# A change to a kernel

A Trainium2 kernel in raw Bass for eight cores. Each change is traced through the code before it is run; then its result is given, and at the end why.

## The inputs

From the reference program:

~~~python
kernel_name = 'mk_seq_postln_d1_jaxref_1024_66a343'
def setup_inputs(seed: int = 0):
    np.random.seed(seed)
    _w = jnp.asarray
    def _L0_attn_setup():
        import jax, jax.numpy as jnp
        import numpy as np
        B, N, D, H, BS = (4, 4096, 1024, 16, 64)
        key = jax.random.key(seed)
        ks = jax.random.split(key, 5)
        s = 0.02
        w = lambda k: jax.random.normal(k, (D, D), dtype=jnp.float32) * s
        return {'x': jax.random.normal(ks[0], (B, N, D), dtype=jnp.float32), 'Wq': w(ks[1]), 'bq': jnp.zeros((D,), jnp.float32), 'Wk': w(ks[2]), 'bk': jnp.zeros((D,), jnp.float32), 'Wv': w(ks[3]), 'bv': jnp.zeros((D,), jnp.float32), 'Wo': w(ks[4]), 'bo': jnp.zeros((D,), jnp.float32), 'global_indices': jnp.array([0, N // BS - 1], dtype=jnp.int32)}
    _L0_attn_in = _L0_attn_setup()
    def _L0_ffn_setup():
        import jax, jax.numpy as jnp
        import numpy as np
        B, S, D, H, E, K = (4, 2048, 1024, 4096, 4, 2)
        key = jax.random.key(seed)
        ks = jax.random.split(key, 7)
        s1 = 1.0 / np.sqrt(D)
        s2 = 1.0 / np.sqrt(H)
        return {'x': jax.random.normal(ks[0], (B, S, D), jnp.float32), 'w1': jax.random.uniform(ks[1], (E, D, H), jnp.float32, -s1, s1), 'b1': jax.random.uniform(ks[2], (E, H), jnp.float32, -s1, s1), 'w2': jax.random.uniform(ks[3], (E, H, D), jnp.float32, -s2, s2), 'b2': jax.random.uniform(ks[4], (E, D), jnp.float32, -s2, s2), 'wr': jax.random.uniform(ks[5], (D, E), jnp.float32, -s1, s1), 'br': jax.random.uniform(ks[6], (E,), jnp.float32, -s1, s1)}
    _L0_ffn_in = _L0_ffn_setup()
    _d = {
        "L0_attn_x": _L0_attn_in["x"],
        "L0_attn_Wq": _L0_attn_in["Wq"],
        "L0_attn_bq": _L0_attn_in["bq"],
        "L0_attn_Wk": _L0_attn_in["Wk"],
        "L0_attn_bk": _L0_attn_in["bk"],
        "L0_attn_Wv": _L0_attn_in["Wv"],
        "L0_attn_bv": _L0_attn_in["bv"],
        "L0_attn_Wo": _L0_attn_in["Wo"],
        "L0_attn_bo": _L0_attn_in["bo"],
        "L0_attn_global_indices": _L0_attn_in["global_indices"],
        "L0_ffn_w1": _L0_ffn_in["w1"],
        "L0_ffn_b1": _L0_ffn_in["b1"],
        "L0_ffn_w2": _L0_ffn_in["w2"],
        "L0_ffn_b2": _L0_ffn_in["b2"],
        "L0_ffn_wr": _L0_ffn_in["wr"],
        "L0_ffn_br": _L0_ffn_in["br"],
    }
    _x0 = _d["L0_attn_x"]
    _d["L0_attn_x"] = jax.random.normal(jax.random.fold_in(jax.random.key(seed), 1), (16, 2048, 1024), dtype=_x0.dtype)
    del _x0
    return _d
~~~

## The kernel

This version passes the check below. Parts that the changes do not touch are left out, as marked.

~~~python
from contextlib import ExitStack
import numpy as np
import concourse.bass as bass
import concourse.mybir as mybir
from concourse.bass_utils import run_bass_kernel_spmd
F32 = mybir.dt.float32
BF16 = mybir.dt.bfloat16
U32 = mybir.dt.uint32
AF = mybir.ActivationFunctionType
ALU = mybir.AluOpType
AX = mybir.AxisListType
N_CORES = 8
B_CORE = 2
SEQ = 2048
D = 1024
NH = 16
DH = 64
BS = 64
NB = SEQ // BS
E = 4
HID = 4096
TOK = B_CORE * SEQ
NPR = 8
NCH = SEQ // 128
NBLK = TOK // 128
TILE = 512
NFULL, NHALF = 14, 7
ORDER = ("F",) * NFULL + ("H",) * NHALF
NT = len(ORDER)
NQ = [4 if o == "F" else 2 for o in ORDER]
QC = [sum(NQ[:j]) for j in range(NT + 1)]
CS_HC = (1, 3, 4, 6, 7)
CAP = TOK
VT = 40
GROUPS = ((0, 8), (8, 8), (16, 8), (24, 6), (30, 2))
XLD = [(kind, NCH * b + c) for b in range(B_CORE) for kind in "wo" for c in range(NCH)]
XIDX = {key: i for i, key in enumerate(XLD)}
TRASH = 512
SEMS = (
    "const", "vi", "mqk", "cst_ld", "bo_ld", "bvb_ld", "wv_ld", "wo_ld", "wqk_ld0", "wqk_ld1",
    "xt_ld0", "xt_ld1", "xt_ld2", "xt_ld3", "bq8", "init_st", "wrb_ld", "rp_ld", "won_ld", "sm3", "wo_ps", "wow", "xws", "lg_ps", "lg_rd",
    "pp_ps0", "pp_ps1", "pp_ev0", "pp_ev1", "vg_cp", "g_cp", "gq_cp",
    "s_ps", "mx", "exp", "t_ps", "pt_ev", "pv_ps", "rz", "nrm", "ctx",
    "rmx", "rrz",
    "ct_ps", "ct_ev", "o_ps", "r_add", "bst", "agg", "lnv", "rstd", "nmr", "x1",
    "xr_ld0", "xr_ld1", "xr_ld2", "bo_s", "bo3", "cvt", "acc_st0", "acc_st1", "acc_st2", "xs_st0", "xs_st1",
    "rt", "rt_m", "rt_d", "rt_e", "rk_ps", "rt_i", "mc", "vt_st", "cn_ps", "idx", "cz",
    "cast0", "castr",
    "w1_ld0", "w1_ld1", "w1_ld2", "w1_ld3", "w1_ld4", "w1_ld5", "w1_ld6", "w1_ld7",
# ... lines 50 to 55 left out
def build_program(g_gather, g_keep):
    NK = len(g_keep)
    nc = bass.Bass("TRN2", target_bir_lowering=False)
    def hbm(name, shape, dt, kind="Internal"):
        return nc.dram_tensor(name, shape, dt, kind=kind).ap()
    IN = "ExternalInput"
# ... lines 62 to 87 left out
    S = {n: es.enter_context(nc.semaphore(n)) for n in SEMS}
    def sb(es_, name, shape, dtype):
        return es_.enter_context(nc.sbuf_tensor(name, shape, dtype))
    def psum(name, shape, dtype):
        return es.enter_context(nc.psum_tensor(name, shape, dtype))
# ... lines 93 to 120 left out
    wnew = sb(es, "wnew", [128, NT], U32)
    dum = sb(es, "dum", [1, 1], F32)
    tab = sb(es, "tab", [128, 2 * QC[NT]], U32)
    es_a = ExitStack()
# ... lines 125 to 128 left out
    V = sb(es_a, "V", [128, NCH * NH * 65], BF16)
    qT = [sb(es_a, f"qT{i}", [128, SEQ], BF16) for i in range(2)]
    wo = sb(es_a, "wo_sb", [128, 8 * D], BF16)
    ctx = sb(es_a, "ctx", [128, NCH * D], BF16)
    kTg = [sb(es_a, f"kTg{i}", [128, 128], BF16) for i in range(2)]
    qTg = [sb(es_a, f"qTg{i}", [128, 128], BF16) for i in range(2)]
# ... lines 135 to 150 left out
    with ExitStack() as e1:
        P = [sb(e1, f"P{i}", [128, 768], BF16) for i in range(3)]
        PT = [sb(e1, f"PT{i}", [128, 768], BF16) for i in range(2)]
        P_row = sb(e1, "P_row", [128, SEQ], BF16)
        PT_row = sb(e1, "PT_row", [128, SEQ], BF16)
        ntmp = [sb(e1, f"ntmp{i}", [128, 256], F32) for i in range(2)]
    es_a.close()
    wr_b = wv.bitcast(F32)
    won = ctx[:, 8 * D:16 * D]
    wrp = ctx.bitcast(F32)[:, 3584:3584 + 32]
    bop = ctx.bitcast(F32)[:, 3616:3624]
    sm = ctx.bitcast(F32)[:, 3624:3664]
    smr = ctx.bitcast(F32)[:, 3664:3704]
    sm3 = ctx[:, 7424:7544]
    wof = ctx.bitcast(F32)[:, 3800:3832]
    wor = ctx.bitcast(F32)[:, 3840:3872]
    vinit = junk.bitcast(U32)[:, 0:VT * 8]
    zrow = xb16[0]
    bo_b, bo_r = ctx.bitcast(F32)[:, 0:D], ctx.bitcast(F32)[:, D:2 * D]
    bo_p = [ctx[:, 4 * D:5 * D], ctx[:, 5 * D:6 * D], ctx[:, 6 * D:7 * D]]
    junkF = junk.bitcast(F32)
    es_f = ExitStack()
# ... lines 173 to 196 left out
    NPAIRS = NPR * B_CORE
    RANKS_AT = {}
    for g, (k0, nb) in enumerate(GROUPS):
        RANKS_AT.setdefault(min(k0 + nb, k0 - k0 % NCH + NCH - 1), []).append(g)
    def n_acc(i):
        return sum(1 for j in range(i % 3, i + 1, 3) if XLD[j][0] == "o")
    def next_rows(j, hf, q):
        n2 = NQ[j + 1] if j + 1 < NT else 0
        at = NQ[j] * hf + q
        return [q2 for q2 in range(n2) if max(0, 2 * NQ[j] - 1 - n2 + q2) == at]
    R1_STEP = {3: 0, 4: 1, 5: 2, 6: 3}
    R2_STEP = {7: 0, 8: 1, 9: 2, 10: 3}
    RT_STEP = {12: 0, 13: 1}
    RV_STEP = 15
    POS = {}
    nbank = [0, 0]
    def put(key, bank):
        POS[key] = (bank, nbank[bank])
        nbank[bank] += 1
    def kq_in_pair(n):
        return (n + 1) % NPR != 0
    def kq_part(n, c):
        m, s = (n + 1, c - 2) if c >= 2 else (n, c + 14)
        if m % NPR == 0 or m >= NPAIRS:
            return None
        return m, (s // 2) % 4, s // 8, s % 2
    def put_kq(n):
        for tt in range(4):
            put(("k", n, tt), 0)
            put(("q", n, tt), 1)
    def put_v(b):
        for c in range(NCH):
            put(("v", b, c, 0), 0)
            put(("v", b, c, 1), 1)
    put_kq(0)
    put_v(0)
    for n in range(NPAIRS):
        for c in range(NCH):
# ... lines 235 to 240 left out
            if NK and c in R2_STEP:
                put(("r2", n, 0, R2_STEP[c]), 1 if R2_STEP[c] < 3 else 0)
            if NK and c in RT_STEP:
                put(("rt", n, 0, RT_STEP[c]), 0)
# ... lines 245 to 257 left out
    def kq_col(t, which, dc):
        return wqk[t % 2][:, 1024 * which + 128 * dc:1024 * which + 128 * dc + 128]
    def vcol(c, h):
        return V[:, (NH * c + h) * 65:(NH * c + h) * 65 + 65]
    glob = set(g_keep)
    def plain_parts(c):
        keep = [g for g in (2 * c, 2 * c + 1) if g not in glob]
        if len(keep) == 2:
            return 0, 128
        if len(keep) == 0:
            return None
        return (0, 64) if keep[0] % 2 == 0 else (64, 128)
    def run_sync(sp):
        sp.dma_start(bqk[:, :], bqk_h).then_inc(S["cst_ld"], 16)
# ... lines 272 to 285 left out
        def load_x(i):
            if i >= 3:
                kind, k = XLD[i - 3]
                if kind == "w":
                    sp.wait_ge(S["xws"], E * (k + 1))
                else:
                    sp.wait_ge(S[f"acc_st{i % 3}"], 32 * n_acc(i - 3))
            k = XLD[i][1]
            sp.dma_start(xr[i % 3][:, :], x_h[128 * k:128 * k + 128, :]).then_inc(S[f"xr_ld{i % 3}"], 16)
# ... lines 295 to 313 left out
                    load_x(i + 3)
        sp.wait_ge(S["o_ps"], 2 * NBLK)
        sp.wait_ge(S["ct_ev"], NBLK)
        for i in range(3):
            sp.wait_ge(S[f"acc_st{i}"], 32 * n_acc(len(XLD) - 3 + (i - len(XLD)) % 3))
        for i in range(2):
            sp.wait_ge(S[f"xs_st{i}"], 16 * 16)
        sp.dma_start(b1a[:, :].rearrange("p (e k) -> p e k", k=32),
                     b1_h.rearrange("(e p) k -> p e k", p=128)).then_inc(S["b1a_ld"], 16)
        for i in range(32):
            e, k = i // 8, i % 8
            if i:
                sp.wait_ge(S["csm"], 8 * i)
            if i == 0:
                sp.wait_ge(S["cast0"], 16 * 16)
            if i == 8:
                sp.wait_ge(S["castr"], 48 * 16)
            sp.dma_start(w2c[:, :], w2s[k][128 * e:128 * e + 128, :]).then_inc(S["w2c_ld"], 16)
        sp.wait_ge(S["ft_ps"], QC[NT])
        sp.dma_start(b2sb, b2_h).then_inc(S["b2_ld"], 16)
        for i in range(4):
            sp.wait_ge(S[f"sc{i}"], 16 * len(range(i, 2 * QC[NT], 4)))
        sp.wait_ge(S["y_ps"], 2 * QC[NT])
        for g in range(8):
            for j in range(4):
                k = 4 * g + j
                for i in range(2):
                    sp.dma_start(tb[k][:, 512 * i:512 * i + 512],
                                 acc[i][128 * k:128 * k + 128, :]).then_inc(S[f"tl{g}"], 16)
        for k in range(NBLK):
            sp.wait_ge(S["t_y"], k + 1)
            sp.dma_start(y_h[128 * k:128 * k + 128, :], tb[k][:, :]).then_inc(S["y_st"], 16)
        sp.wait_ge(S["y_st"], 16 * NBLK)
    def run_gpsimd(gp):
        def load_wqk(n):
            if n >= 2:
                for w in range(2):
                    bank, m = POS[("kq"[w], n - 2, 3)]
                    gp.wait_ge(S[f"pp_ps{bank}"], m + 1)
            gp.dma_start(wqk[n % 2][:, :], wqk_h[n % NPR]).then_inc(S[f"wqk_ld{n % 2}"], 16)
        def load_xT(b):
            for t in range(4):
                gp.dma_start(xT[:, 4096 * t:4096 * t + 4096], xT_h[b][t]).then_inc(S[f"xt_ld{t}"], 16)
        load_wqk(0)
        load_xT(0)
        gp.dma_start(wv[:, :], wv_h).then_inc(S["wv_ld"], 16)
        gp.dma_start(bv_b[:, :], bv_h.partition_broadcast(128)).then_inc(S["bvb_ld"], 16)
        gp.memset(ones_bf[:, :], 1.0)
        gp.memset(ones32[:, :], 1.0)
        gp.memset(ident[:, :], 0.0)
        gp.memset(mq[:, :], 1.0)
        gp.memset(mk[:, :], -1e30)
        gp.memset(epsc[:, :], 1e-5)
        gp.memset(mcar[:, :], 0.0)
        gp.memset(mcar_bf[:, :], 0.0)
        for e in range(E):
            gp.memset(wts4[:, e:e + 1], float(E - e))
            gp.memset(ebase[:, e:e + 1], float(CAP * e))
        gp.memset(V[:, :].rearrange("p (c k) -> p c k", k=65)[:, :, 64:65], 1.0)
        gp.iota(k512[:, :], [[512, 8]], base=256, channel_multiplier=0, allow_small_or_imprecise_dtypes=True)
        gp.iota(iotu[:, 0:NFULL], [[2, NFULL]], base=0, channel_multiplier=0, allow_small_or_imprecise_dtypes=True)
        gp.iota(iotu[:, NFULL:NT], [[1, NHALF]], base=2 * NFULL, channel_multiplier=0,
                allow_small_or_imprecise_dtypes=True)
        for i, (d, de) in enumerate(((16, 1), (16, 1), (16, 1), (-48, -3), (16, 1), (16, 1), (16, 1), (16, 0))):
            gp.memset(bse[:, i:i + 1], float(d))
            gp.memset(bse[:, 8 + i:9 + i], float(de))
        gp.iota(iotp[:, :], [[0, 1]], base=0, channel_multiplier=1, allow_small_or_imprecise_dtypes=True)
        gp.iota(dd[:, :].rearrange("p (b k w) -> p b k w", k=2, w=2)[:, :, :, 0], [[128, NBLK], [0, 2]],
                base=0, channel_multiplier=1)
        gp.memset(zrow[:, :], 0.0)
        gp.memset(bo3[:, :], 0.0)
        gp.memset(vinit, 0).then_inc(S["vi"], 1)
        gp.wait_ge(S["vi"], 1)
        gp.iota(vinit.rearrange("p (t q w) -> p t q w", q=4, w=2)[:, :, :, 0], [[0, VT], [128, 4]],
                base=TOK, channel_multiplier=1).then_inc(S["vi"], 1)
        gp.affine_select(out=ident[:, :], in_=ident[:, :], compare_op=ALU.not_equal, fill=1.0,
                         base=0, pattern=[[-1, 128]], channel_multiplier=1)
        gp.affine_select(out=mq[:, :], in_=mq[:, :], compare_op=ALU.is_gt, fill=0.0,
                         base=1, pattern=[[1, 128]], channel_multiplier=-64).then_inc(S["mqk"], 1)
        gp.affine_select(out=mk[:, :], in_=mk[:, :], compare_op=ALU.is_gt, fill=0.0,
                         base=-191, pattern=[[1, 256]], channel_multiplier=192).then_inc(S["mqk"], 1)
        gp.wait_ge(S["mqk"], 2)
        gp.affine_select(out=mq[:, :], in_=mq[:, :], compare_op=ALU.is_gt, fill=0.0,
                         base=64, pattern=[[-1, 128]], channel_multiplier=64)
        gp.affine_select(out=mk[:, :], in_=mk[:, :], compare_op=ALU.is_gt, fill=0.0,
                         base=256, pattern=[[-1, 256]], channel_multiplier=-192)
        gp.affine_select(out=ltri[:, :], in_=ones_bf[:, :], compare_op=ALU.is_gt, fill=0.0,
                         base=0, pattern=[[1, 128]], channel_multiplier=-1).then_inc(S["const"], 1)
        jobs = [(w, s, k, e) for e in range(E) for k in range(8)
                for w, s in ((w1_h, w1s), (w2_h, w2s))]
        def cast(i):
            src, dst, k, e = jobs[i]
            gp.dma_start(dst[k][128 * e:128 * e + 128, :],
                         src[k][128 * e:128 * e + 128, :]).then_inc(S["cast0" if e == 0 else "castr"], 16)
        load_wqk(1)
        gp.dma_start(won, won_h).then_inc(S["won_ld"], 16)
        gp.dma_start(wo[:, :], wo_h).then_inc(S["wo_ld"], 16)
        for b in range(B_CORE):
            for pr in range(NPR):
                n = NPR * b + pr
                gp.wait_ge(S["s_ps"], 16 * n + 1)
                if n + 2 < NPAIRS:
                    load_wqk(n + 2)
                if pr == NPR - 1 and b + 1 < B_CORE:
                    bank, m = POS[("q", n, 3)]
                    gp.wait_ge(S[f"pp_ps{bank}"], m + 1)
                    load_xT(b + 1)
                    gp.wait_ge(S["xws"], E * NCH * (b + 1))
                    gp.dma_start(wv[:, :], wv_h).then_inc(S["wv_ld"], 16)
                for i in range(4):
                    cast(4 * n + i)
            for g, (k0, nb) in enumerate(GROUPS):
                if k0 // NCH == b:
                    gp.wait_ge(S["rt_i"], g + 1)
                    gp.wait_ge(S["init_st"], 64)
                    for j in range(2 * k0, 2 * (k0 + nb)):
                        gp.indirect_dma_start(vt, bass.IndirectOffsetOnAxis(ap=slot[:, j:j + 1], axis=0),
                                              dd[:, 2 * j:2 * j + 2], None).then_inc(S["vt_st"], 16)
        def load_tab(j):
            gp.indirect_dma_start(tab[:, 2 * QC[j]:2 * QC[j + 1]], None, vt8 if NQ[j] == 4 else vt4,
                                  bass.IndirectOffsetOnAxis(ap=vidx[:, j:j + 1], axis=0)).then_inc(S["tab_ld"], 16)
        def load_rows(j):
            gp.wait_ge(S["tab_ld"], 16 * (j + 1))
            if j:
                gp.wait_ge(S["ft_ps"], QC[j])
            for q in range(NQ[j]):
                t = 2 * (QC[j] + q)
                gp.indirect_dma_start(xg[:, D * q:D * q + D], None, xs,
                                      bass.IndirectOffsetOnAxis(ap=tab[:, t:t + 1], axis=0)
                                      ).then_inc(S["xg_ld"], 16)
        def load_b1(j):
            if j:
                gp.wait_ge(S["h_act"], 32 * (j - 1) + 1)
            gp.indirect_dma_start(b1g[j % 2][:, :], None, b1_h,
                                  bass.IndirectOffsetOnAxis(ap=widx[:, j:j + 1], axis=0)).then_inc(S["b1_ld"], 16)
        def load_w(dst, srcs, sem, k, j):
            gp.indirect_dma_start(dst[:, 4096 * k:4096 * k + 4096], None, srcs[k],
                                  bass.IndirectOffsetOnAxis(ap=wnew[:, j:j + 1], axis=0),
                                  bounds_check=last_w, oob_is_err=False).then_inc(S[f"{sem}{k}"], 16)
        last_w = gp.snap(gp.to_reg(128 * E - 1))
        gp.wait_ge(S["idx"], 1)
        gp.wait_ge(S["cast0"], 16 * 16)
        gp.wait_ge(S["castr"], 48 * 16)
        gp.wait_ge(S["o_ps"], 2 * NBLK)
        for i in range(3):
            gp.wait_ge(S[f"acc_st{i}"], 32 * n_acc(len(XLD) - 3 + (i - len(XLD)) % 3))
        for i in range(2):
            gp.wait_ge(S[f"xs_st{i}"], 16 * 16)
        load_w(w1sb, w1s, "w1_ld", 0, 0)
        gp.wait_ge(S["vt_st"], 16 * 64)
        load_tab(0)
        load_b1(0)
        load_rows(0)
        for k in range(1, 8):
            load_w(w1sb, w1s, "w1_ld", k, 0)
        for k in range(4):
            load_w(w2sb, w2s, "w2_ld", k, 0)
        for j in range(NT):
            if j:
                gp.wait_ge(S["y_ps"], 2 * QC[j])
            for k in range(4, 8):
                load_w(w2sb, w2s, "w2_ld", k, j)
            if j + 1 < NT:
                load_tab(j + 1)
                load_rows(j + 1)
                load_b1(j + 1)
                for k in range(8):
                    gp.wait_ge(S["h_ps"], 32 * j + 4 * k + 4)
                    load_w(w1sb, w1s, "w1_ld", k, j + 1)
            for hf in range(2):
                for q in range(NQ[j]):
                    s = 2 * QC[j] + NQ[j] * hf + q
                    gp.wait_ge(S["y_ev"], s + 1)
                    if s:
                        gp.wait_ge(S[f"sc{(s - 1) % 4}"], 16 * ((s - 1) // 4 + 1))
                    t = 2 * (QC[j] + q)
                    gp.indirect_dma_start(
                        acc[hf], bass.IndirectOffsetOnAxis(ap=tab[:, t:t + 1], axis=0),
                        ysb[s % 4][:, :], None, compute_op=ALU.add).then_inc(S[f"sc{s % 4}"], 16)
                if hf == 0 and j + 1 < NT:
                    gp.wait_ge(S["y_ps"], 2 * QC[j] + NQ[j])
                    for k in range(4):
                        load_w(w2sb, w2s, "w2_ld", k, j + 1)
        gp.wait_ge(S["cs_ev"], 2)
        for k in range(NBLK):
            if k % 4 == 0:
                gp.wait_ge(S[f"tl{k // 4}"], 16 * 8)
            gp.tensor_tensor(tb[k][:, 512:1024], tb[k][:, 512:1024], csum[:, 512:1024],
                             ALU.add).then_inc(S["t_adp"], 1)
    def run_tensor(pe):
        pe.wait_ge(S["const"], 1)
        def claim(key):
            bank, m = POS[key]
            if m:
                pe.wait_ge(S[f"pp_ev{bank}"], m)
            return bank
        def kq_half(n, tt, which, half):
            if which == 0 and tt == 0:
                pe.wait_ge(S[f"wqk_ld{n % 2}"], 16 * (n // 2 + 1))
            if which == 0 and n % NPR == 0:
                pe.wait_ge(S[f"xt_ld{tt}"], 16 * (n // NPR + 1))
            if half == 0:
# ... lines 516 to 522 left out
        def kq_tile(n, tt, which):
            kq_half(n, tt, which, 0)
            kq_half(n, tt, which, 1)
        def v_tile(b, c, half):
            bank = claim(("v", b, c, half))
            if c == 0 and half == 0:
                pe.wait_ge(S["wv_ld"], 16 * (b + 1))
            for dc in range(8):
                o = 4096 * (c // 4) + 512 * dc + 128 * (c % 4)
                mm = pe.matmul(psP[bank][:, :], xT[:, o:o + 128],
                               wv[:, D * dc + 512 * half:D * dc + 512 * half + 512], start=dc == 0, stop=dc == 7)
            mm.then_inc(S[f"pp_ps{bank}"], 1)
        def scores(n, c):
            G = 16 * n + c
# ... lines 537 to 546 left out
            if G >= 2:
                pe.wait_ge(S["exp"], G - 1)
            lo = 128 * c
            parts = ((0, lo, 256),) if c < NCH - 1 else ((0, lo, 128), (128, 0, 128))
            for i, (at, k0, w) in enumerate(parts):
                for u in range(2):
                    o = 1024 * (G % 2) + 512 * u + at
# ... lines 554 to 563 left out
        def turn(n, c):
            G = 16 * n + c
# ... lines 566 to 576 left out
        def values(n, c):
            G = 16 * n + c
            pe.wait_ge(S["pt_ev"], G + 1)
            if G:
                pe.wait_ge(S["nrm"], G)
            if c == 0:
                pe.wait_ge(S["vg_cp"], n // NPR + 1)
# ... lines 584 to 595 left out
        def row_scores(n, i, j, again):
            bank = claim((("r1", "r2")[again], n, i, j))
            if again == 0 and j == 0 and i == 0:
                pe.wait_ge(S["gq_cp"], n + 1)
            for u in range(2):
                mm = pe.matmul(psP[bank][64 * u:64 * u + 64, :], qTg[n % 2][64 * u:64 * u + 64, 64 * i:64 * i + 64],
                               kT[n % 2][64 * u:64 * u + 64, 512 * j:512 * j + 512], start=True, stop=True)
            mm.then_inc(S[f"pp_ps{bank}"], 1)
        def row_turn(n, i, half):
            bank = claim(("rt", n, i, half))
            for j in (2 * half, 2 * half + 1):
                bank2, m2 = POS[("r2", n, i, j)]
                pe.wait_ge(S[f"pp_ev{bank2}"], m2 + 1)
            for j in range(8):
                ci = 8 * half + j
                mm = pe.matmul(psPb[bank][:, 128 * j:128 * j + 128], P_row[:, 128 * ci:128 * ci + 128],
                               ident[:, :], start=True, stop=True, is_transpose=True)
            mm.then_inc(S[f"pp_ps{bank}"], 1)
        def row_values(n, i):
            bank = claim(("rv", n, i))
            for half in range(2):
                bank2, m2 = POS[("rt", n, i, half)]
                pe.wait_ge(S[f"pp_ev{bank2}"], m2 + 1)
            for u in range(2):
                for ci in range(16):
                    mm = pe.matmul(psP[bank][64 * u:64 * u + 64, 0:65],
                                   PT_row[:, 128 * ci + 64 * u:128 * ci + 64 * u + 64],
                                   vcol(ci, 2 * (n % NPR) + u), start=ci == 0, stop=ci == 15)
            mm.then_inc(S[f"pp_ps{bank}"], 1)
        def ctx_turn(k):
            b, c = k // NCH, k % NCH
            if c == 0:
                pe.wait_ge(S["ctx"], 128 * (b + 1))
                pe.wait_ge(S["pt_ev"], 128 * (b + 1))
                if NK:
# ... lines 631 to 634 left out
            for f in range(8):
                mm = pe.matmul(psT[:, 128 * f:128 * f + 128], ctx[:, D * c + 128 * f:D * c + 128 * f + 128],
                               ident[:, :], start=True, stop=True, is_transpose=True)
            mm.then_inc(S["ct_ps"], 1)
        def out_proj(k):
            c = k % NCH
# ... lines 641 to 643 left out
            if c < 2:
                pe.wait_ge(S["exp"], 128 * (k // NCH + 1))
            else:
                pe.wait_ge(S["r_add"], 2 * (k - 1))
            if k == 0:
# ... lines 649 to 665 left out
        def ranks(g):
# ... lines 667 to 670 left out
            k0, nb = GROUPS[g]
            pe.wait_ge(S["nrm"], 128 * (k0 // NCH + 1))
            pe.wait_ge(S["lg_rd"], min(k0 + nb + 1, k0 - k0 % NCH + NCH))
            pe.matmul(psV[:, 0:4 * nb], ltri[:, :], msel[:, 0:4 * nb], start=True, stop=False)
# ... lines 675 to 747 left out
        def rows_turn(j, q):
            pe.wait_ge(S["xg_ld"], 16 * QC[j + 1])
            if QC[j] + q:
                pe.wait_ge(S["ft_ev"], QC[j] + q)
            else:
                pe.wait_ge(S["ct_ev"], NBLK)
            for dc in range(8):
                mm = pe.matmul(psT[:, 128 * dc:128 * dc + 128], xg[:, D * q + 128 * dc:D * q + 128 * dc + 128],
                               ident[:, :], start=True, stop=True, is_transpose=True)
            mm.then_inc(S["ft_ps"], 1)
# ... lines 758 to 799 left out
    def run_scalar(ac):
        def q_evac(n, tt):
            bank, m = POS[("q", n, tt)]
            ac.wait_ge(S[f"pp_ps{bank}"], m + 1)
            if n == 0 and tt == 0:
                ac.wait_ge(S["bq8"], 1)
            cut = 0 if tt else 64
            if tt == 0:
                ac.activation(qT[n % 2][:, SEQ - 64:SEQ], psP[bank][:, 0:64], AF.Identity,
                              bias=bq8[:, n % NPR:n % NPR + 1], scale=0.125)
            ac.activation(qT[n % 2][:, 512 * tt + cut - 64:512 * tt + 448], psP[bank][:, cut:512], AF.Identity,
                          bias=bq8[:, n % NPR:n % NPR + 1], scale=0.125).then_inc(S[f"pp_ev{bank}"], 1)
        def k_evac(n, tt):
            bank, m = POS[("k", n, tt)]
            ac.wait_ge(S[f"pp_ps{bank}"], m + 1)
            ac.activation(kT[n % 2][:, 512 * tt:512 * tt + 512], psP[bank][:, :], AF.Identity,
                          bias=bqk[:, 8 + n % NPR:9 + n % NPR]).then_inc(S[f"pp_ev{bank}"], 1)
        def soft(n, c):
            G = 16 * n + c
            ac.wait_ge(S["mx"], G + 1)
            if G >= 3:
                ac.wait_ge(S["t_ps"], G - 2)
            for u in range(2):
                o = 1024 * (G % 2) + 512 * u
                ac.activation(P[G % 3][:, 384 * u:384 * u + 256], psS[:, o:o + 256], AF.Exp,
                              bias=nmx[G % 3][:, u:u + 1])
                a = ac.activation(P[G % 3][:, 384 * u + 256:384 * u + 384], psS[:, o + 256:o + 384], AF.Exp,
                                  bias=nmx[G % 3][:, 2 + u:3 + u])
            a.then_inc(S["exp"], 1)
        def turned(n, c):
            G = 16 * n + c
            ac.wait_ge(S["t_ps"], G + 1)
            if G >= 2:
                ac.wait_ge(S["pv_ps"], G - 1)
            ac.activation(PT[G % 2][:, :], psT[:, 0:768], AF.Copy).then_inc(S["pt_ev"], 1)
        def row_soft(n, i, j):
            R = NK * n + i
            if j == 0:
                ac.wait_ge(S["rmx"], R + 1)
                if R:
                    before = (n, i - 1) if i else (n - 1, NK - 1)
                    for half in range(2):
                        bank, m = POS[("rt", *before, half)]
# ... lines 843 to 850 left out
        for b in range(B_CORE):
# ... lines 852 to 872 left out
            def ctx_turned(k):
                ac.wait_ge(S["ct_ps"], k + 1)
                if k >= 2:
                    ac.wait_ge(S["o_ps"], 2 * (k - 1))
                ac.activation(ctxT[k % 2][:, :], psT[:, :], AF.Copy).then_inc(S["ct_ev"], 1)
# ... lines 878 to 901 left out
        ac.activation(gb1a[:, :], b1a[:, :], AF.Gelu).then_inc(S["gb1a"], 1)
        for j in range(NT):
            w = 128 * NQ[j]
            ac.wait_ge(S["b1_ld"], 16 * (j + 1))
            if j >= 2:
                ac.wait_ge(S["h_sub"], 32 * (j - 1))
            ac.activation(gb1[j % 2][:, :], b1g[j % 2][:, :], AF.Gelu).then_inc(S["gb1"], 1)
            for hc in range(32):
                m = 32 * j + hc
                ac.wait_ge(S["h_ps"], m + 1)
                if hc == 0 and j:
                    ac.wait_ge(S["y_ps"], 2 * QC[j])
                ac.activation(hT[:, TILE * hc:TILE * hc + w], psS[:, 512 * (m % 4):512 * (m % 4) + w], AF.Gelu,
                              bias=b1g[j % 2][:, hc:hc + 1]).then_inc(S["h_act"], 1)
        for half in range(2):
            ac.wait_ge(S["cs_ps"], half + 1)
            ac.activation(csum[:, 512 * half:512 * half + 512], psS[:, 512 * half:512 * half + 512],
                          AF.Copy).then_inc(S["cs_ev"], 1)
        for k in range(NBLK):
            i = k % 2
            ac.wait_ge(S["t_agg"], k + 1)
            ac.activation(mv[i][:, 2:3], mv[i][:, 1:2], AF.Ln, bias=epsc[:, :]).then_inc(S["t_ln"], 1)
            ac.wait_ge(S["t_ln"], k + 1)
            ac.activation(mv[i][:, 2:3], mv[i][:, 2:3], AF.Exp, scale=-0.5).then_inc(S["t_rs"], 1)
            ac.wait_ge(S["t_rs"], k + 1)
            ac.activation(mv[i][:, 3:4], mv[i][:, 0:1], AF.Copy, scale=mv[i][:, 2:3]).then_inc(S["t_nm"], 1)
            ac.wait_ge(S["t_nm"], 2 * k + 1)
            ac.activation(mv[i][:, 3:4], mv[i][:, 3:4], AF.Copy, scale=-1.0).then_inc(S["t_nm"], 1)
            ac.wait_ge(S["t_nm"], 2 * k + 2)
            ac.activation(tb[k][:, :], tb[k][:, :], AF.Identity, bias=mv[i][:, 3:4],
                          scale=mv[i][:, 2:3]).then_inc(S["t_y"], 1)
    def run_vector(v):
        n_rt = 0
        def k_evac(n, tt):
            bank, m = POS[("k", n, tt)]
            v.wait_ge(S[f"pp_ps{bank}"], m + 1)
            v.tensor_scalar(kT[n % 2][:, 512 * tt:512 * tt + 512], psP[bank][:, :],
                            bqk[:, 8 + n % NPR:9 + n % NPR], None, ALU.add).then_inc(S[f"pp_ev{bank}"], 1)
        def gq_copies(n):
            bank, m = POS[("q", n, 3)]
            v.wait_ge(S[f"pp_ev{bank}"], m + 1)
            for i, g in enumerate(g_keep):
                cp = v.tensor_copy(qTg[n % 2][:, 64 * i:64 * i + 64], qT[n % 2][:, 64 * g:64 * g + 64])
            cp.then_inc(S["gq_cp"], 1)
        def g_copies(n):
            bank, m = POS[("k", n, 3)]
            v.wait_ge(S[f"pp_ev{bank}"], m + 1)
            for i, g in enumerate(g_gather):
                r = (g + 1) % NB
                cp = v.tensor_copy(kTg[n % 2][:, 64 * i:64 * i + 64], kT[n % 2][:, 64 * r:64 * r + 64])
            cp.then_inc(S["g_cp"], 1)
        def v_evac(b, c):
            for half in range(2):
                bank, m = POS[("v", b, c, half)]
                v.wait_ge(S[f"pp_ps{bank}"], m + 1)
                v.tensor_tensor(
                    V[:, 65 * (NH * c + 8 * half):65 * (NH * c + 8 * half + 8)].rearrange(
                        "p (h k) -> p h k", k=65)[:, :, 0:64],
                    psP[bank][:, :].rearrange("p (h k) -> p h k", k=64),
                    bv_b[:, 512 * half:512 * half + 512].rearrange("p (h k) -> p h k", k=64),
                    ALU.add).then_inc(S[f"pp_ev{bank}"], 1)
        def vg_copies(b):
            for half in range(2):
                bank, m = POS[("v", b, NCH - 1, half)]
                v.wait_ge(S[f"pp_ev{bank}"], m + 1)
            for i, g in enumerate(g_gather):
                r = (g + 1) % NB
                cp = v.tensor_copy(vg[64 * i:64 * i + 64, :],
                                   V[64 * (r % 2):64 * (r % 2) + 64, 65 * NH * (r // 2):65 * NH * (r // 2 + 1)])
            cp.then_inc(S["vg_cp"], 1)
        def maxes(n, c):
            G = 16 * n + c
            v.wait_ge(S["s_ps"], G + 1)
            if G >= 3:
                v.wait_ge(S["exp"], G - 2)
            s3 = psS[:, 1024 * (G % 2):1024 * (G % 2) + 1024].rearrange("p (u k) -> p u k", k=512)
            v.reduce_max(nmx[G % 3][:, 0:2], s3[:, :, 0:256], AX.X, negate=True)
            v.reduce_max(nmx[G % 3][:, 2:4], s3[:, :, 256:384], AX.X, negate=True).then_inc(S["mx"], 1)
        def normal(n, c):
            G = 16 * n + c
            v.wait_ge(S["pv_ps"], G + 1)
            o4 = psV[:, 0:260].rearrange("p (k w) -> p k w", w=65)
            if G:
                v.wait_ge(S["nrm"], G)
            v.reciprocal(rzt[:, :].unsqueeze(2), o4[:, :, 64:65]).then_inc(S["rz"], 1)
            v.wait_ge(S["rz"], G + 1)
            if G >= 2:
                v.wait_ge(S["ctx"], G - 1)
            v.tensor_tensor(ntmp[G % 2][:, :].rearrange("p (k w) -> p k w", w=64), o4[:, :, 0:64],
                            rzt[:, :].unsqueeze(2).broadcast_to([128, 4, 64]), ALU.mult).then_inc(S["nrm"], 1)
            v.wait_ge(S["nrm"], G + 1)
            parts = plain_parts(c)
            pr = n % NPR
            if c == 0 and n == NPR:
                v.wait_ge(S["ct_ps"], NCH)
            if parts is None:
                v.memset(dum[:, :], 0.0).then_inc(S["ctx"], 1)
            else:
                lo, hi = parts
                t4 = ntmp[G % 2][lo:hi, :].rearrange("p (u s w) -> p u s w", s=2, w=64)
                v.tensor_tensor(ctx[lo:hi, D * c + 128 * pr:D * c + 128 * pr + 128].rearrange(
                    "p (u w) -> p u w", w=64), t4[:, :, 0, :], t4[:, :, 1, :], ALU.add).then_inc(S["ctx"], 1)
        def row_max(n, i, j):
            R = NK * n + i
            bank, m = POS[("r1", n, i, j)]
            v.wait_ge(S[f"pp_ps{bank}"], m + 1)
            v.reduce_max(rmx4[:, j:j + 1], psP[bank][:, :], AX.X).then_inc(S[f"pp_ev{bank}"], 1)
            if j == 3:
                v.wait_ge(S[f"pp_ev{bank}"], m + 1)
                if R >= 2:
                    before = divmod(R - 2, NK)
                    for j2 in (2, 3):
                        bank2, m2 = POS[("r2", *before, j2)]
                        v.wait_ge(S[f"pp_ev{bank2}"], m2 + 1)
                v.reduce_max(rnmx[:, R % 2:R % 2 + 1], rmx4[:, :], AX.X, negate=True).then_inc(S["rmx"], 1)
        def row_turned(n, i, half):
            R = NK * n + i
            bank, m = POS[("rt", n, i, half)]
            v.wait_ge(S[f"pp_ps{bank}"], m + 1)
            if R:
                before = (n, i - 1) if i else (n - 1, NK - 1)
                bank2, m2 = POS[("rv", *before)]
                v.wait_ge(S[f"pp_ps{bank2}"], m2 + 1)
            v.tensor_copy(PT_row[:, 1024 * half:1024 * half + 1024], psPb[bank][:, :]).then_inc(S[f"pp_ev{bank}"], 1)
        def row_normal(n, i):
            R, g = NK * n + i, g_keep[i]
            bank, m = POS[("rv", n, i)]
            v.wait_ge(S[f"pp_ps{bank}"], m + 1)
            v.reciprocal(rrzt[:, :], psP[bank][:, 64:65]).then_inc(S["rrz"], 1)
            v.wait_ge(S["rrz"], R + 1)
            for u in range(2):
                o = D * (g // 2) + 128 * (n % NPR) + 64 * u
                cp = v.tensor_scalar(ctx[64 * (g % 2):64 * (g % 2) + 64, o:o + 64],
                                     psP[bank][64 * u:64 * u + 64, 0:64], rrzt[64 * u:64 * u + 64, :], None, ALU.mult)
            cp.then_inc(S[f"pp_ev{bank}"], 1)
        def x_router(b, m):
            k, e = NCH * b + m // E, m % E
            i = XIDX["w", k]
            v.wait_ge(S[f"xr_ld{i % 3}"], 16 * (i // 3 + 1))
            if m == 0:
                v.wait_ge(S["wrb_ld"], 16 * (b + 1))
            if k == 0 and e == 0:
                v.wait_ge(S["init_st"], 64)
            else:
                v.wait_ge(S["xws"], E * k + e)
            v.scalar_tensor_tensor(junk[:, :], xr[i % 3][:, :], 1.0, wr_b[:, D * e:D * e + D], ALU.mult,
                                   ALU.mult, accum_out=xw[:, E * k + e:E * k + e + 1]).then_inc(S["xws"], 1)
        def in_three(parts, x, rest):
            for i in range(3):
                step(v.tensor_copy(parts[i], rest if i else x))
                if i < 2:
                    step(v.tensor_tensor(rest, rest if i else x, parts[i], ALU.subtract))
        def router_small():
            v.wait_ge(S["rp_ld"], 32)
            step(v.tensor_copy(sm[:, 0:32], wrp))
            w3 = wrp.rearrange("p (c e) -> p e c", e=E)
            step(v.reduce_sum(sm[:, 32:36], w3, AX.X))
            b3 = smr[:, 0:32].rearrange("p (e c) -> p e c", c=8)
            step(v.tensor_tensor(b3, w3, bop.unsqueeze(1).broadcast_to([128, E, 8]), ALU.mult))
            step(v.reduce_sum(sm[:, 36:40], b3, AX.X))
            in_three([sm3[:, 40 * i:40 * i + 40] for i in range(3)], sm, smr)
            v.memset(dum[:, :], 0.0).then_inc(S["sm3"], 1)
        def router_out():
            v.wait_ge(S["wo_ps"], 1)
            step(v.reduce_sum(wof.rearrange("p (c e) -> p c e", e=E),
                              psV[:, 320:416].rearrange("p (c s e) -> p c e s", s=3, e=E), AX.X))
            step(v.reduce_sum(wb[:, :], psV[:, 416:440].rearrange("p (s k) -> p k s", s=3), AX.X))
            w4 = wow[:, :].rearrange("p (c s e) -> p s c e", s=3, e=E)
            in_three([w4[:, i] for i in range(3)], wof.rearrange("p (c e) -> p c e", e=E),
                     wor.rearrange("p (c e) -> p c e", e=E))
            v.memset(dum[:, :], 0.0).then_inc(S["wow"], 1)
        def step(op):
            nonlocal n_rt
            op.then_inc(S["rt"], 1)
            n_rt += 1
            v.wait_ge(S["rt"], n_rt)
        def choose(g):
            k0, nb = GROUPS[g]
            if g:
                v.wait_ge(S["rk_ps"], g)
                v.wait_ge(S["rt_i"], g)
                v.wait_ge(S["rt_e"], g)
            v.wait_ge(S["lg_rd"], k0 + nb)
            v.wait_ge(S["rstd"], k0 + nb)
            def be(t):
                return t[:, 0:E * nb].rearrange("p (b e) -> p b e", e=E)
            def wide(t):
                return t[:, 0:nb].unsqueeze(2).broadcast_to([128, nb, E])
            def each(t):
                return t[:, 0:E].unsqueeze(1).broadcast_to([128, nb, E])
            L, eq, sel1, L2, sel2, _ = rtt
            m1, mx, m2, mx2, df, e2, r1, g2 = rts
            m4 = mva[:, 4 * k0:4 * (k0 + nb)].rearrange("p (b w) -> p b w", w=4)
            q = slice(E * k0, E * (k0 + nb))
            step(v.tensor_tensor(L[:, 0:E * nb], lgr[:, q], xw[:, q], ALU.add))
            step(v.tensor_tensor(be(L), be(L), each(wb[:, E:2 * E]), ALU.add))
            step(v.tensor_tensor(be(L2), m4[:, :, 0:1].broadcast_to([128, nb, E]), each(wb), ALU.mult))
            step(v.tensor_tensor(be(L), be(L), be(L2), ALU.subtract))
            step(v.tensor_tensor(be(L), be(L), m4[:, :, 2:3].broadcast_to([128, nb, E]), ALU.mult))
            step(v.tensor_tensor(be(L), be(L), each(br_b), ALU.add))
            step(v.reduce_max(m1[:, 0:nb], be(L), AX.X))
            step(v.tensor_tensor(be(eq), be(L), wide(m1), ALU.is_ge))
            step(v.tensor_tensor(be(eq), be(eq), each(wts4), ALU.mult))
            step(v.reduce_max(mx[:, 0:nb], be(eq), AX.X))
            step(v.tensor_tensor(be(sel1), be(eq), wide(mx), ALU.is_ge))
            step(v.scalar_tensor_tensor(L2[:, 0:E * nb], sel1[:, 0:E * nb], -1e30, L[:, 0:E * nb], ALU.mult, ALU.add))
            step(v.reduce_max(m2[:, 0:nb], be(L2), AX.X))
            step(v.tensor_tensor(be(eq), be(L2), wide(m2), ALU.is_ge))
            step(v.tensor_tensor(be(eq), be(eq), each(wts4), ALU.mult))
            step(v.reduce_max(mx2[:, 0:nb], be(eq), AX.X))
            step(v.tensor_tensor(be(sel2), be(eq), wide(mx2), ALU.is_ge))
            v.tensor_tensor(msel[:, 0:E * nb], sel1[:, 0:E * nb], sel2[:, 0:E * nb], ALU.add).then_inc(S["rt_m"], 1)
            v.tensor_tensor(df[:, 0:nb], m2[:, 0:nb], m1[:, 0:nb], ALU.subtract).then_inc(S["rt_d"], 1)
        def place(g):
            k0, nb = GROUPS[g]
            def be(t):
                return t[:, 0:E * nb].rearrange("p (b e) -> p b e", e=E)
            L, eq, sel1, L2, sel2, vs = rtt
            m1, mx, m2, mx2, df, e2, r1, g2 = rts
            v.wait_ge(S["rt_e"], g + 1)
            step(v.tensor_scalar(r1[:, 0:nb], e2[:, 0:nb], 1.0, None, ALU.add))
            step(v.reciprocal(r1[:, 0:nb], r1[:, 0:nb]))
            step(v.tensor_tensor(g2[:, 0:nb], e2[:, 0:nb], r1[:, 0:nb], ALU.mult))
# ... lines 1125 to 1128 left out
            step(v.tensor_tensor(be(vs), psV[:, 0:E * nb].rearrange("p (b e) -> p b e", e=E),
                                 ebase[:, :].unsqueeze(1).broadcast_to([128, nb, E]), ALU.add))
            step(v.tensor_tensor(L[:, 0:E * nb], sel1[:, 0:E * nb], vs[:, 0:E * nb], ALU.mult))
            step(v.reduce_sum(m1[:, 0:nb], be(L), AX.X))
# ... lines 1133 to 1137 left out
            step(v.reduce_sum(mx[:, 0:E], msel[:, 0:E * nb].rearrange("p (b e) -> p e b", e=E), AX.X))
            step(v.tensor_tensor(mcar[:, :], mcar[:, :], mx[:, 0:E], ALU.add))
            v.tensor_copy(mcar_bf[:, :], mcar[:, :]).then_inc(S["mc"], 1)
            v.wait_ge(S["mc"], g + 1)
        v.wait_ge(S["cst_ld"], 32)
        v.tensor_scalar(bq8[:, :], bqk[:, 0:8], 0.125, None, ALU.mult).then_inc(S["bq8"], 1)
        for tt in range(4):
            k_evac(0, tt)
# ... lines 1146 to 1151 left out
        for i in range(3):
            rest = bo_r if i else bo_b
            v.tensor_copy(bo_p[i], rest).then_inc(S["bo_s"], 1)
            v.wait_ge(S["bo_s"], 2 * i + 1)
# ... lines 1156 to 1163 left out
        for b in range(B_CORE):
# ... lines 1165 to 1201 left out
            for c in range(NCH):
# ... lines 1203 to 1213 left out
                for half in range(2):
                    v.wait_ge(S["o_ps"], 2 * k + half + 1)
                    o = 1024 * (c % 2) + 512 * half
                    t = xr[x % 3][:, 512 * half:512 * half + 512]
                    v.tensor_tensor(t, psS[:, o:o + 512], t, ALU.add).then_inc(S["r_add"], 1)
                    v.wait_ge(S["r_add"], 2 * k + half + 1)
                    if k >= 2 and half == 0:
# ... lines 1221 to 1241 left out
        step(v.reduce_sum(ln[:, 0:E], c48, AX.X))
        step(v.tensor_scalar(ln[:, 0:E], ln[:, 0:E], 2.0, None, ALU.mult))
        step(v.scalar_tensor_tensor(ln[:, E:8], ln[:, 0:E], 256.0, ne[:, 0:E], ALU.mult, ALU.is_lt))
        l24 = ln[:, :].rearrange("p (g e) -> p g e", e=E)
        u24 = cum[:, :].rearrange("p (g e) -> p g e", e=E)
        step(v.tensor_copy(u24[:, :, 0:1], l24[:, :, 0:1]))
        for i in range(1, E):
            step(v.tensor_tensor(u24[:, :, i:i + 1], u24[:, :, i - 1:i], l24[:, :, i:i + 1], ALU.add))
        step(v.tensor_scalar(cum[:, E:8], cum[:, E:8], cum[:, E - 1:E], None, ALU.add))
        step(v.tensor_tensor(dl[:, :], bse[:, 0:8], ln[:, :], ALU.subtract))
        step(v.tensor_tensor(dl[:, 3:7], dl[:, 3:7], ln[:, 0:E], ALU.add))
        step(v.tensor_tensor(dl[:, 4:8], dl[:, 4:8], ln[:, 0:E], ALU.subtract))
        GE3 = junkF[:, 0:8 * NT].rearrange("p (j s) -> p j s", s=8)
        T3 = junkF[:, 8 * NT:16 * NT].rearrange("p (j s) -> p j s", s=8)
        EJ, WI = rtt[1][:, 0:NT], rtt[2][:, 0:NT]
# ... lines 1257 to 1259 left out
        step(v.reduce_sum(WI, T3, AX.X))
        step(v.tensor_scalar(WI, WI, 128.0, iotp[:, 0:1], ALU.mult, ALU.add))
        step(v.tensor_copy(widx[:, :], WI))
        WN = rtt[3][:, 0:NT]
        step(v.tensor_copy(WN[:, 0:1], WI[:, 0:1]))
        step(v.tensor_tensor(WN[:, 1:NT], WI[:, 1:NT], WI[:, 0:NT - 1], ALU.is_equal))
        step(v.scalar_tensor_tensor(WN[:, 1:NT], WN[:, 1:NT], float(128 * E), WI[:, 1:NT], ALU.mult, ALU.add))
        step(v.tensor_copy(wnew[:, :], WN))
        step(v.tensor_tensor(T3, GE3, dl[:, :].unsqueeze(1).broadcast_to([128, NT, 8]), ALU.mult))
        step(v.reduce_sum(EJ, T3, AX.X))
        step(v.tensor_tensor(EJ, EJ, iotu[:, :], ALU.add))
        step(v.tensor_scalar(EJ[:, 0:NFULL], EJ[:, 0:NFULL], 64.0, iotp[:, 0:1], ALU.mult, ALU.add))
        step(v.tensor_scalar(EJ[:, NFULL:NT], EJ[:, NFULL:NT], 128.0, iotp[:, 0:1], ALU.mult, ALU.add))
        v.tensor_copy(vidx[:, :], EJ).then_inc(S["idx"], 1)
        def rows_turned(j, q):
            v.wait_ge(S["ft_ps"], QC[j] + q + 1)
            if q == 0 and j:
                v.wait_ge(S["h_ps"], 32 * j)
            v.tensor_copy(xTf[:, :].rearrange("p (c t) -> p c t", t=TILE)[:, :, 128 * q:128 * q + 128],
                          psT[:, :].rearrange("p (c t) -> p c t", t=128)).then_inc(S["ft_ev"], 1)
# ... lines 1280 to 1288 left out
        for j in range(NT):
            w = 128 * NQ[j]
            v.wait_ge(S["gb1"], j + 1)
            for hc in range(32):
                m = 32 * j + hc
                v.wait_ge(S["h_act"], m + 1)
                t = hT[:, TILE * hc:TILE * hc + w]
                v.tensor_scalar(t, t, gb1[j % 2][:, hc:hc + 1], None, ALU.subtract).then_inc(S["h_sub"], 1)
                if j and NQ[j] == 4 and hc % 8 in CS_HC and n_cs < 256:
                    i, r = n_cs // 8, n_cs % 8
# ... lines 1299 to 1301 left out
                    if n_cs == 0:
                        v.wait_ge(S["gb1a"], 1)
                        v.wait_ge(S["cz"], 1)
                    else:
                        v.wait_ge(S["csm"], n_cs)
                    col = 32 * e + 8 * (k % 4) + r
                    a = cacc[:, 512 * (k // 4):512 * (k // 4) + 512]
                    v.scalar_tensor_tensor(a, w2c[:, 512 * r:512 * r + 512], gb1a[:, col:col + 1], a, ALU.mult,
                                           ALU.add).then_inc(S["csm"], 1)
                    n_cs += 1
            for hf in range(2):
                for q in range(NQ[j]):
# ... lines 1314 to 1317 left out
                    g = 2 * (QC[j] + q) + 1
                    v.tensor_scalar(ysb[s % 4][:, :], psP[s % 2][:, :], gateF[:, g:g + 1], None,
                                    ALU.mult).then_inc(S["y_ev"], 1)
                    for q2 in next_rows(j, hf, q):
# ... lines 1322 to 1324 left out
        for k in range(NBLK):
            i = k % 2
            if k % 4 == 0:
                v.wait_ge(S[f"tl{k // 4}"], 16 * 8)
            v.tensor_tensor(tb[k][:, 0:512], tb[k][:, 0:512], csum[:, 0:512], ALU.add).then_inc(S["t_add"], 1)
            if k >= 2:
                v.wait_ge(S["t_y"], k - 1)
# ... lines 1332 to 1345 left out
def _gi_semantics(gi, nb):
    gi = [int(v) for v in np.asarray(gi).tolist()]
    wrapped = [v + nb if v < 0 else v for v in gi]
    g_gather = [min(max(v, 0), nb - 1) for v in wrapped]
    g_keep = sorted({v for v in wrapped if 0 <= v < nb})
    return g_gather, g_keep
def kernel(L0_attn_x, L0_attn_Wq, L0_attn_bq, L0_attn_Wk, L0_attn_bk,
# ... lines 1353 to 1356 left out
    B = x.shape[0]
    g_gather, g_keep = _gi_semantics(L0_attn_global_indices, NB)
    nc = build_program(g_gather, g_keep)
    def f32(a):
        return np.ascontiguousarray(a, dtype=np.float32)
    def by_part(w):
        w = f32(w).T.reshape(8, 128, D)
        return f32(w.transpose(1, 0, 2))
# ... lines 1365 to 1396 left out
~~~

## The check

Each version is built for the chip and then run in the instruction-level simulator with its race detector on. The run must end, and the outputs must be finite and agree with the reference within bounds. A version can fail by a data race, a semaphore race, a deadlock, NaN or inf, wrong values, a read of memory that it has not written, or a refusal by the build. The simulator fills memory that was never written with NaN and refuses most reads of bytes that still belong to an earlier tile.

## Change 1, to the kernel above

~~~diff
--- before.py
+++ after.py
@@ -401,6 +401,22 @@
                          base=0, pattern=[[1, 128]], channel_multiplier=-1).then_inc(S["const"], 1)
         jobs = [(w, s, k, e) for e in range(E) for k in range(8)
                 for w, s in ((w1_h, w1s), (w2_h, w2s))]
+        def add_up(n, c):
+            G = 16 * n + c
+            gp.wait_ge(S["nrm"], G + 1)
+            if G:
+                gp.wait_ge(S["ctx"], G)
+            parts = plain_parts(c)
+            pr = n % NPR
+            if c == 0 and n == NPR:
+                gp.wait_ge(S["ct_ps"], NCH)
+            if parts is None:
+                gp.memset(dum[:, :], 0.0).then_inc(S["ctx"], 1)
+            else:
+                lo, hi = parts
+                t4 = ntmp[G % 2][lo:hi, :].rearrange("p (u s w) -> p u s w", s=2, w=64)
+                gp.tensor_tensor(ctx[lo:hi, D * c + 128 * pr:D * c + 128 * pr + 128].rearrange(
+                    "p (u w) -> p u w", w=64), t4[:, :, 0, :], t4[:, :, 1, :], ALU.add).then_inc(S["ctx"], 1)
         def cast(i):
             src, dst, k, e = jobs[i]
             gp.dma_start(dst[k][128 * e:128 * e + 128, :],
@@ -422,6 +438,8 @@
                     gp.dma_start(wv[:, :], wv_h).then_inc(S["wv_ld"], 16)
                 for i in range(4):
                     cast(4 * n + i)
+                for c in range(NCH):
+                    add_up(n, c)
             for g, (k0, nb) in enumerate(GROUPS):
                 if k0 // NCH == b:
                     gp.wait_ge(S["rt_i"], g + 1)
@@ -989,18 +1007,6 @@
                 v.wait_ge(S["ctx"], G - 1)
             v.tensor_tensor(ntmp[G % 2][:, :].rearrange("p (k w) -> p k w", w=64), o4[:, :, 0:64],
                             rzt[:, :].unsqueeze(2).broadcast_to([128, 4, 64]), ALU.mult).then_inc(S["nrm"], 1)
-            v.wait_ge(S["nrm"], G + 1)
-            parts = plain_parts(c)
-            pr = n % NPR
-            if c == 0 and n == NPR:
-                v.wait_ge(S["ct_ps"], NCH)
-            if parts is None:
-                v.memset(dum[:, :], 0.0).then_inc(S["ctx"], 1)
-            else:
-                lo, hi = parts
-                t4 = ntmp[G % 2][lo:hi, :].rearrange("p (u s w) -> p u s w", s=2, w=64)
-                v.tensor_tensor(ctx[lo:hi, D * c + 128 * pr:D * c + 128 * pr + 128].rearrange(
-                    "p (u w) -> p u w", w=64), t4[:, :, 0, :], t4[:, :, 1, :], ALU.add).then_inc(S["ctx"], 1)
         def row_max(n, i, j):
             R = NK * n + i
             bank, m = POS[("r1", n, i, j)]
~~~

### Trace

1. The diff, hunk by hunk.
   - Hunk 1 adds `add_up(n, c)` to `run_gpsimd`. It waits on `nrm`, `ctx` and `ct_ps`, reads `ntmp[G % 2]`, writes a slice of `ctx` (or `dum`), and increments `ctx`.
   - Hunk 2 calls `add_up(n, 0..15)` at the end of each pair's trip on the gpsimd queue, after the four casts.
   - Hunk 3 removes from the vector's `normal` the wait on `nrm`, the wait on `ct_ps`, and the add or memset that incremented `ctx`.

2. Operand legality. The index list is `[0, 63]` and NB is 32, so `g_keep` is `[0]` and `g_gather` is `[0, 31]`. `plain_parts(0)` gives (64, 128) and every other c gives (0, 128); the `dum` branch is never taken. Inputs are fp32 slices of `ntmp` and the output is a bf16 slice of `ctx`. All lie in SBUF, so the Trainium skill's PSUM page, which bars GpSimd from PSUM, does not bite.

3. Is `ntmp` written before it is read? The vector multiply increments `nrm` on completion and `add_up` waits for G + 1. For G = 0 that is 1, for G = 130 it is 131, for G = 255 it is 256. The read follows the write each time.

4. Can slot G % 2 be overwritten early? `normal` keeps `if G >= 2: v.wait_ge(S["ctx"], G - 1)`. For G = 2 it needs ctx at 1, which is `add_up` 0 having finished with slot 0; for G = 255 it needs 254. All increments of `ctx` now come from gpsimd, each preceded by `gp.wait_ge(S["ctx"], G)`, so the count is one chain and no other increment can meet a wait.

5. Waits removed from the vector. The loss of `nrm >= G + 1` is covered for `rzt`, since the next call begins with `v.wait_ge(S["nrm"], G)` under its own G. The `ct_ps >= 16` wait moves with the write: `add_up(8, 0)` holds it. `row_normal` for pair 8 also writes `ctx`, in partitions 0 to 63 of chunk 0. Its row values come at step 15, by which time the vector has passed `ctx` waits above 129, and ctx 129 needs the moved `ct_ps` wait.

6. Early aliases of `ctx`: `won`, `bo_b`, `bo_p`, `sm`. Was the old order the vector's program order? The `nrm` increment for G sits at the same place in that program, so anything the vector awaited before the old write is awaited before `nrm` reaches G + 1. `router_out` holds the wait on `wo_ps`. Its call site is left out, but the relation to `normal` is kept.

7. Gpsimd now feeds the vector, so each gpsimd wait ahead of `add_up(n, 0)` must be met with ctx at only 16n. The vector can then complete `normal` for G = 16n (needs 16n - 1) and G = 16n + 1 (needs 16n), and stops inside G = 16n + 2, which needs 16n + 1.

8. The ordinary trip: `s_ps >= 16n + 1` needs the first score of the pair. `load_wqk(n + 2)` waits for tiles ("k", n, 3) and ("q", n, 3). By `kq_part`, c = 0 and c = 1 give s = 14 and 15, so the last half of ("q", n, 3) goes out at step 1 of pair n. `values` for G waits for `nrm >= G`, so step 1 asks for about 16n + 1, which the two allowed normals provide. The step order on the tensor queue is left out, but the margin holds on the printed counts.

9. The trip n = 7 has a further wait: `gp.wait_ge(S["xws"], E * NCH * (b + 1))`, which is 64. It stands before `wv` is reloaded, before the casts, and now before `add_up(7, 0)`. Who raises `xws`? The vector's `x_router(0, m)`, once for each m from 0 to 63.

10. With ctx at 112, the vector completes `normal` for G = 112 and 113 and blocks in G = 114 on `ctx >= 113`. That count comes only from `add_up(7, 0)`, which stands behind `xws >= 64`. So all 64 router calls of batch 0 must be issued before `normal(7, 2)`. If even one comes later, the vector waits on gpsimd and gpsimd waits on the vector.

11. Where are the calls? The vector's pair loop is left out, so the printed lines do not settle it. A batch has 8 pairs of 16 steps, 128 steps for 64 calls: an even spread is one call every second step, with the last in pair 7. A schedule of one call per step would end about pair 4 and close the question. The wait for `xws` is printed in the last pair, which fits a spread running to the end, where before it delayed only a reload and four casts. Batch 1 has no such wait, because `b + 1 < B_CORE` is false.

12. Between batches, gpsimd waits for `rt_i` 1 and 2 before pair 8. `RANKS_AT` puts groups 0 and 1 at k = 8 and 15, inside batch 0's projection. The vector's next need of gpsimd is `normal` for G = 130, wanting ctx 129. By the printed counts nothing in batch 0's tail needs ctx above 128.

13. Reuse after the `e1` stack closes: `ctx_turn` waits for ctx at 256 before the last projection, so the final `ntmp` reads precede `o_ps`, and the gpsimd weight loads wait for that. No overlap appears.

14. Weighing: data order, values, operand rules and the `ctx` chain close on printed lines. The exposed place is the wait for 64 router counts now standing ahead of `add_up(7, 0)`. It is a cycle if any router call of batch 0 falls after `normal(7, 2)`. The call positions are unseen, so this is a likelihood, not a proof. An even spread is the more natural reading, so a hang in pair 7 is the leading forecast, with a pass close behind.

Verdict before the run: it deadlocks (chance of passing: 42 in 100).

### Result

The version failed with a data race.

~~~text
RaceCondition: Serialization hazard (Pool instruction with Q7 core 4 reading SBUF partitions 64-79 then Pool instruction with Q7 core 0 reading SBUF partitions 64-79): the earlier instruction completes at semaphore $171 >= 512 and engine Pool has only waited for $171 >= 0 when the current instruction issues; two Q7 cores both reading, or both writing, the same 16 SBUF partitions at the same time can corrupt data and hang the Pool engine (seen on trn2 hardware). Make the Pool engine wait for the earlier instruction's completion before it issues the current one.
Earlier instruction:
I-1142 :  PL DMACopy out=[dt.uint32@vt_set:[[2, 20480], [1, 2]]] in=[dt.uint32@dd_set+62:[[128, 128], [1, 2]], dt.uint32@slot_set+31:[[64, 128], [1, 1]], R[Pool_last_index]] queue=qPoolDynamic mode=Copy oob_is_err=True cce_op=AluOpType.bypass single_packet=False ant_dge_precooked=False  update:S[vt_st]+=16
Current instruction:
I-1154 :  PL TensorTensor out=[dt.bfloat16@ctx_set+1048576:[[16384, 64], [1, 128]]] in=[dt.float32@ntmp0_set+16384:[[256, 64], [128, 2], [1, 64]], dt.float32@ntmp0_set+16448:[[256, 64], [128, 2], [1, 64]]] op=AluOpType.add  update:S[ctx]++1
~~~

## Trying a fix

The message pairs two Pool instructions. The earlier one, I-1142, reads `slot` at column 31: it is the last of the `vt` scatters after batch 0. Groups 0 and 1 issue 16 + 16 of them, each adding 16 to `vt_st`, hence 512. Core 4 reads partitions 64-79 for it. The current one, I-1154, is `add_up(8, 0)`: `plain_parts(0)` is (64, 128), and cores count from the operand's start partition, so core 0 reads 64-79. The added call `add_up(n, c)` brought this pair about: nothing between them waits on `vt_st`, whose only printed wait, for 1024, follows both batches. A repair can make Pool wait for 512 before this add. Later adds follow in the queue; inside a batch the `ctx` chain separates half and full operands. The first-add branch is the latest sufficient place.

~~~diff
--- before.py
+++ after.py
@@ -411,4 +411,5 @@
             if c == 0 and n == NPR:
                 gp.wait_ge(S["ct_ps"], NCH)
+                gp.wait_ge(S["vt_st"], 16 * 2 * NCH)
             if parts is None:
                 gp.memset(dum[:, :], 0.0).then_inc(S["ctx"], 1)
~~~

The wait asks for 16 * 2 * 16 = 512, exactly what the 32 scatters already issued supply, so it cannot hang; the next `vt_st` increments are issued later on the same queue and stay ordered after it. Pairs 9 to 15 repeat a pattern that ran clean in batch 0, without the wait on `xws`. What remains is a hidden ordering fault in batch 1 or in memory reused after it, on left-out lines; that weighs little. Chance of passing: 86 in 100.

The patched version passed the check.

The run confirms that 512 closes the reported pair and that no other fault hides behind it in this check; the patched version was not run on a chip. It cures the fault by ordering the scatters' reads before the add. The price is that `add_up(8, 0)` can no longer overlap unfinished `vt` scatters. The wait could also stand right after batch 0's scatter loop, but there it would hold back pair 8's weight load and casts too.

## Why change 1 failed

The rule that decides is the message's: two Q7 cores may not both read, or both write, the same 16 SBUF partitions at once. The Trainium skill's GPSIMD page adds that consecutive Pool instructions are no barrier between cores. In the original kernel this add ran on the vector engine, and Pool's next compute, the `tb` adds, came after `gp.wait_ge(S["vt_st"], 16 * 64)`. The hazard is real on trn2; harm from this pair was not run.

The trace in hindsight. Step 12 missed the fault, though its printed counts hold. It stood at the exact boundary, "Between batches, gpsimd waits for `rt_i` 1 and 2 before pair 8", and asked only about deadlock. The `gp.indirect_dma_start(vt, ...)` calls behind those waits were never set beside the next Pool compute. Step 2 had already found the (64, 128) start, but drew from it only that the `dum` branch is never taken.

Steps 11 and 14 leaned on an assumed even spread of `x_router` calls. The `xws >= 64` wait before `add_up(7, 0)` is unchanged in the patched version, and that run ended, so the suspected cycle is not there. The failing run, too, issued `add_up(8, 0)`, past that wait. Step 10's conditional arithmetic holds; only the placement was guessed. Step 14's claim that data order and operand rules "close on printed lines" does not stand: no wait ordered the scatters' reads before the add's.

To carry over. When compute is moved onto the Pool queue, list its neighbours there, indirect DMAs included, and compare operand start partitions. Where different starts let two cores both read, or both write, the same 16 partitions, as a start of 64 after a start of 0 did here, look for a wait that proves the earlier instruction complete, as 512 on `vt_st` does here, or an explicit drain.
